# A change to a kernel

A Trainium2 kernel in raw Bass. Each change is traced through the code before it is run; then its result is given, and at the end why.

## The inputs

The reference program's inputs, by name, type and shape:

~~~text
x: float32 [64, 64, 512]
itok_B_0_6: int32 [64]
L0_cond_W: float32 [512, 512]
L0_cond_A: float32 [8, 16, 512]
L0_cond_Bm: float32 [8, 512, 16]
L0_cond_scalings: float32 [8]
L0_ffn_Wsh_up: float32 [2, 512, 256]
L0_ffn_Wsh_down: float32 [2, 256, 512]
L0_ffn_Wrt_up: float32 [16, 512, 256]
L0_ffn_Wrt_down: float32 [16, 256, 512]
L0_ffn_W_router: float32 [512, 16]
~~~

## The kernel

This version passes the check below. Parts that the changes do not touch are left out, as marked.

~~~python
from contextlib import ExitStack
import concourse.bass as bass
from concourse import mybir
F32 = mybir.dt.float32
BF16 = mybir.dt.bfloat16
F16 = mybir.dt.float16
I32 = mybir.dt.int32
U32 = mybir.dt.uint32
ALU = mybir.AluOpType
ACT = mybir.ActivationFunctionType
AX_X = mybir.AxisListType.X
RMAX = bass.bass_isa.ReduceOp.max
P = 128
B, S, H = 64, 64, 512
TOK = B * S
HK = H // P
D = 256
DM = D // P
E_SH, E_RT = 2, 16
K_TOP = 2
N_AD, RANK = 8, 16
AR = N_AD * RANK
assert AR == P
CHUNK = 256
NT = CHUNK // P
NB = CHUNK // S
NC = TOK // CHUNK
TT = TOK // P
EM = E_SH * DM
EARLY = 6
LATE = NC - EARLY
NJ = (TOK * K_TOP + E_RT * (P - 1)) // P
NJ += NJ % 2
GRP = 8
NG = TT // GRP * K_TOP
WU, WD = HK * D, DM * H
UP_HI, UP_LO, DN_HI, DN_LO = 0, WU, 2 * WU, 2 * WU + WD
WE = 2 * (WU + WD)
SPLITS = 2 * (E_RT + 1)
A_HALF = NC // 2
SCALED = SH_UP, SH_DN, RT_UP, RT_DN, C_EARLY, C_ALL = range(6)
SH_FIRST, SH_REST, ROUTED = range(3)
EXP_ONE = 1 << 23
TOP = 14
BIAS = 127
HEAD = 2 * (TOP + 1) + H.bit_length() - 1 - (TOP + 1)
assert EARLY == NC - EARLY - 4 and EARLY <= A_HALF and NC % 4 == 0 and NC == E_RT and EM == HK and NG == 8
def adaln_moe_kernel(nc, xT, x_rows, idx, WT, AT, BmT, scal, sh_up, sh_dn, rt_w, w_r, out):
    ctx = ExitStack()
    with ctx:
        def sb(name, shape, dt=F32):
            return ctx.enter_context(nc.sbuf_tensor(name, shape, dt))
        def sem(name):
            return ctx.enter_context(nc.semaphore(name))
        def sems(name, n=2):
            return [sem(f"{name}{s}") for s in range(n)]
        xc_dram = nc.dram_tensor("xc_dram", [TOK, H], F32, kind="Internal").ap()
        xcT_dram = nc.dram_tensor("xcT_dram", [NC, P, HK * CHUNK], F32, kind="Internal").ap()
        s_dram = nc.dram_tensor("s_dram", [TOK, H], F32, kind="Internal").ap()
        r_dram = nc.dram_tensor("r_dram", [NJ * P, H], F32, kind="Internal").ap()
        shw = sb("shw", [P, E_SH, WE], F16)
        rtw = sb("rtw", [P, E_RT + 1, WE], F16)
        def arrived(e):
            return rtw[:, bass.ds(e, 1), :].rearrange("p a n -> p (a n)").bitcast(F32)
# ... lines 65 to 77 left out
        def carve(sizes):
            at, views = 0, []
            for shape, dt in sizes:
                n = 1
                for d in shape:
                    n *= d
                words = n * (4 if dt is F32 else 2) // 4
                v = region[:, at:at + words]
                at += words
# ... lines 87 to 101 left out
        late = rtw[:].rearrange("p e n -> p (e n)").bitcast(F32)
        assert (NC + 4 * K_TOP) * NT * H <= E_RT * WE // 2
        def sum_rows(c, n=1):
            return late[:, bass.ds(c * NT * H, n * NT * H)].rearrange("p (t h) -> p t h", h=H)
        def routed_row(slot, r, t):
            at = ((NC + slot * K_TOP + r) * NT + t) * H
            return late[:, at:at + H]
        ident = sb("ident", [P, P])
        lower = sb("lower", [P, P], BF16)
        ones = sb("ones", [P, P], BF16)
        iota_p = sb("iota_p", [P, P], F16)
        iota_j = sb("iota_j", [P, NJ], F16)
        iota_e = sb("iota_e", [P, E_RT])
        tok_no = sb("tok_no", [P, TT])
        part_i = sb("part_i", [P, 1], I32)
        part_f = sb("part_f", [P, 1])
        ad_i = sb("ad_i", [P, 1], I32)
        ad_f = sb("ad_f", [P, 1])
        sc_col = sb("sc_col", [P, 1])
        idx_b = sb("idx_b", [P, B], I32)
        mask = sb("mask", [P, B])
        lg = sb("lg", [P, TT, E_RT])
        lg_c = [sb(f"lg_c{s}", [P, NT, E_RT]) for s in range(2)]
        best_c = [sb(f"best_c{s}", [P, NT, 8]) for s in range(2)]
        best_i_c = [sb(f"best_i_c{s}", [P, NT, 8], U32) for s in range(2)]
        best = sb("best", [P, TT, K_TOP])
        zsum = sb("zsum", [P, TT])
        gate = sb("gate", [P, K_TOP, TT])
        chosen = sb("chosen", [P, K_TOP, TT])
        oh = [sb(f"oh{r}", [P, TT, E_RT], BF16) for r in range(K_TOP)]
        oh_sum = sb("oh_sum", [P, TT, E_RT], BF16)
        cnt_i = sb("cnt_i", [P, E_RT], I32)
        tiles_i = sb("tiles_i", [P, E_RT], I32)
        tiles_f = sb("tiles_f", [P, E_RT])
        end_t = [sb(f"end_t{s}", [P, E_RT]) for s in range(2)]
        start_s = sb("start_s", [P, E_RT])
        pos_f = sb("pos_f", [P, K_TOP, TT])
        pos = sb("pos", [P, K_TOP, TT], I32)
# ... lines 140 to 147 left out
        lot_max = sb("lot_max", [P, 2, E_RT])
        c_chunk = sb("c_chunk", [P, NC])
        largest = sb("largest", [P, len(SCALED)])
        largest_all = sb("largest_all", [P, len(SCALED)])
# ... lines 152 to 156 left out
        def col(v, n):
            return v[:, n:n + 1]
        slot_idx = [sb(f"slot_idx{s}", [P, 1], I32) for s in range(2)]
        row_idx = [sb(f"row_idx{s}", [P, K_TOP, NT], I32) for s in range(4)]
        bank = [ctx.enter_context(nc.psum_tensor(f"bank{i}", [P, 512], F32)) for i in range(8)]
        XA, COND, XPOSE, LOGIT = bank[0], bank[1:3], bank[3:5], bank[5]
        PRE, TOT, INV, TILE_E = bank[6], bank[7], bank[0], bank[5]
        UP, DOWN = bank[1:3], bank[3:5]
        R_XT, R_UP, R_MT, R_DN = [bank[0], bank[5]], bank[6:8], bank[1:3], bank[3:5]
        w_adapters, w_mask, w_cond, w_shared = sem("w_adapters"), sem("w_mask"), sem("w_cond"), sem("w_shared")
        w_loaded = sems("w_loaded", 4)
        lot_max_ready, largest_ready, reduced, scale_ready, un_ready = (
            sem("lot_max_ready"), sem("largest_ready"), sem("reduced"), sem("scale_ready"), sem("un_ready"))
        w_half, w_split, c_chunk_ready = sem("w_half"), sem("w_split"), sem("c_chunk_ready")
        condT_loaded, condT_half, actT_ready = sem("condT_loaded"), sem("condT_half"), sem("actT_ready")
        hid_half, hid_ready = sem("hid_half"), sem("hid_ready")
# ... lines 173 to 186 left out
        up_ready, gelu_ready = sem("up_ready"), sem("gelu_ready")
        down_ready, shared_ready = sem("down_ready"), sem("shared_ready")
        x_loaded, sum_ready = sem("x_loaded"), sem("sum_ready")
        idx_first, idx_ready = sem("idx_first"), sem("idx_ready")
# ... lines 191 to 196 left out
        c_idx_first, c_idx_ready, e_idx_first, e_idx_ready = (
            sem("c_idx_first"), sem("c_idx_ready"), sem("e_idx_first"), sem("e_idx_ready"))
        y_loaded, e_loaded, c_r_loaded = sems("y_loaded"), sem("e_loaded"), sems("c_r_loaded", 4)
        half_weighed, weighed, e_half_weighed, e_weighed = (
            sem("half_weighed"), sem("weighed"), sem("e_half_weighed"), sem("e_weighed"))
        out_stored, e_stored = sem("out_stored"), sem("e_stored")
        block = ctx.enter_context(nc.Block())
        def flat(ap):
            return ap.rearrange("p k t -> p (k t)")
        def chunk_rows(dram, c):
            return dram[bass.ds(c * CHUNK, CHUNK), :].rearrange("(t p) h -> p t h", p=P)
        def chunk_T(dram, c):
            return dram[bass.ds(c, 1)].rearrange("a p n -> p (a n)")
        def tile_rows(dram, n):
            return dram[bass.ds(n * P, P), :]
        def condT_of(first=False):
            return tmp[:] if first else condT_in
        def by_block(v):
            return v.rearrange("p (k t) -> p k t", k=HK)
        @block.sync
        def _(sp):
            sp.dma_start(at_, AT).then_inc(w_adapters, 16)
            sp.dma_start(flat(act_in[0][:]), chunk_T(xT, 0)).then_inc(act_loaded[0], 16)
            sp.dma_start(sc_col[:], scal).then_inc(w_mask, 16)
            sp.dma_start(idx_b[:], idx.partition_broadcast(P)).then_inc(w_mask, 16)
            for dst, src in ((wt, WT), (bmt, BmT), (wr, w_r)):
# ... lines 223 to 228 left out
            def cond_chunk(i, s, more):
                c = 2 * i + s
                if more:
                    sp.wait_ge(act_used, c + 1)
                    sp.dma_start(flat(act_in[s][:]), chunk_T(xT, c + 2)).then_inc(act_loaded[s], 16)
                sp.wait_ge(rows_ready, NT * c + NT)
                sp.dma_start(chunk_rows(xc_dram, c), rows[s][:]).then_inc(rows_stored[s], 16)
                sp.wait_ge(condT_ready, NT * c + NT)
                sp.dma_start(chunk_T(xcT_dram, c), flat(hid[s][:])).then_inc(condT_stored[s], 16)
            with sp.Fori(0, E_RT // 4 - 1) as i:
                for s in range(2):
                    cond_chunk(i, s, True)
                    if s:
                        sp.wait_ge(w_split, 2)
# ... lines 243 to 246 left out
            with sp.Fori(E_RT // 4 - 1, A_HALF - 1) as i:
                for s in range(2):
                    cond_chunk(i, s, True)
            def load_condT(c, first=False):
                sp.dma_start(condT_of(first), chunk_T(xcT_dram, c)).then_inc(condT_loaded, 16)
            def load_x(c):
                sp.dma_start(xres, chunk_rows(x_rows, c)).then_inc(x_loaded, 16)
            sp.wait_ge(condT_stored[0], 16)
            load_condT(0, first=True)
            cond_chunk(A_HALF - 1, 0, False)
            sp.wait_ge(w_split, SPLITS)
            sp.wait_ge(condT_half, 1)
            sp.wait_ge(condT_stored[1], 16)
            load_condT(1)
            load_x(0)
            cond_chunk(A_HALF - 1, 1, False)
            for s in range(2):
                sp.wait_ge(condT_stored[s], 16 * A_HALF)
            def next_condT(c):
                sp.wait_ge(actT_ready, c + 2)
                load_condT(c + 2)
            next_condT(0)
            for c in range(EARLY):
                if c + 1 < EARLY:
                    next_condT(c + 1)
                sp.wait_ge(sum_ready, c + 1)
                sp.dma_start(chunk_rows(s_dram, c), rows[c % 2][:]).then_inc(rows_stored[c % 2], 16)
                if c + 1 < EARLY:
                    load_x(c + 1)
            with sp.Fori(0, NJ // 2) as i:
                for s in range(2):
                    j = 2 * i + s
                    sp.wait_ge(rrow_ready, j + 1)
                    sp.dma_start(tile_rows(r_dram, j), rrow[s]).then_inc(rrow_stored[s], 16)
            def load_y(c, s):
                sp.dma_start(sum_rows(c), chunk_rows(x_rows, c)).then_inc(y_loaded[s], 16)
            def late_loads(i, s):
                next_condT(2 * i + s)
                sp.wait_ge(y_loaded[s], 16 * (i - EARLY // 2 + 1))
                load_y(2 * i + s + 2, s)
            def store_sums(c):
                sp.wait_ge(shared_ready, NT * c + NT)
                sp.dma_start(chunk_rows(out, c), sum_rows(c)).then_inc(out_stored, 16)
            sp.wait_ge(r_dn_ready, NJ)
            for s in range(2):
                load_y(EARLY + s, s)
            late_loads(EARLY // 2, 0)
            for s in range(2):
                sp.wait_ge(rows_stored[s], 16 * (A_HALF + EARLY // 2))
            sp.dma_start(sum_rows(0, EARLY), s_dram[0:EARLY * CHUNK, :].rearrange("(t p) h -> p t h", p=P)).then_inc(e_loaded, 16)
            late_loads(EARLY // 2, 1)
            store_sums(EARLY)
            with sp.Fori(EARLY // 2 + 1, A_HALF - 1) as i:
                for s in range(2):
                    late_loads(i, s)
                    store_sums(2 * i + s - 1)
            sp.wait_ge(e_weighed, EARLY)
            sp.dma_start(out[0:EARLY * CHUNK, :].rearrange("(t p) h -> p t h", p=P), sum_rows(0, EARLY)).then_inc(e_stored, 16)
            for c in range(NC - 3, NC):
                store_sums(c)
            sp.wait_ge(out_stored, 16 * LATE)
            sp.wait_ge(e_stored, 16)
        @block.gpsimd
        def _(pool):
            def iota(dst, n):
                nc.gpsimd.iota(dst, [[1, n]], base=0, channel_multiplier=0,
                               allow_small_or_imprecise_dtypes=True).then_inc(iotas, 1)
            nc.gpsimd.iota(part_i[:], [[0, 1]], base=0, channel_multiplier=1).then_inc(iotas, 1)
            iota(iota_p[:], P)
            iota(iota_j[:], NJ)
            iota(iota_e[:], E_RT)
            nc.gpsimd.iota(tok_no[:], [[P, TT]], base=-TOK // 2, channel_multiplier=1,
                           allow_small_or_imprecise_dtypes=True).then_inc(iotas, 1)
            nc.gpsimd.memset(ident[:], 0.0).then_inc(masks, 1)
            nc.gpsimd.memset(ones[:], 1.0).then_inc(masks, 1)
# ... lines 322 to 327 left out
            def reduce_max(n, a, b):
                pool.wait_ge(largest_ready, n)
                nc.gpsimd.partition_all_reduce(largest_all[:, a:b], largest[:, a:b], P, RMAX).then_inc(reduced, 1)
            reduce_max(1, SH_UP, RT_UP)
            reduce_max(2, RT_UP, C_ALL)
            def add_x(i, s):
                c = 2 * i + s
                pool.wait_ge(shared_ready, NT * c + NT)
                pool.wait_ge(x_loaded, 16 * (c + 1))
                nc.gpsimd.tensor_tensor(rows[s][:], rows[s][:], xres, ALU.add).then_inc(sum_ready, 1)
            def low_condT(c):
                pool.wait_ge(condT_half, c + 1)
                nc.gpsimd.tensor_tensor(actT[c % 2][:, 1], by_block(condT_of(c == 0)), actT[c % 2][:, 0],
                                        ALU.subtract).then_inc(actT_ready, 1)
            def low_hid(c):
                pool.wait_ge(hid_half, c + 1)
                nc.gpsimd.tensor_tensor(hidT[c % 2][:, 1], by_block(tmp[:]), hidT[c % 2][:, 0],
                                        ALU.subtract).then_inc(hid_ready, 1)
            low_condT(0)
            low_condT(1)
            reduce_max(3, C_ALL, C_ALL + 1)
            for c in range(EARLY - 1):
                low_hid(c)
                low_condT(c + 2)
                if c:
                    add_x((c - 1) // 2, (c - 1) % 2)
            pool.wait_ge(sorted_ready, 1)
            for s in range(2):
                pool.wait_ge(rows_stored[s], 16 * A_HALF)
            def gather(i, s, first):
                j = 2 * i + s
                copied = idx_first if first else idx_ready
                if not first:
                    pool.wait_ge(xgT_psum, j - 1)
                nc.gpsimd.tensor_copy(slot_idx[s][:], tok[:, bass.ds(j, 1)]).then_inc(copied, 1)
                pool.wait_ge(sorted_ready, 1)
                pool.wait_ge(copied, j + 1 if first else j - 1)
                nc.gpsimd.indirect_dma_start(
                    out=xg[s], out_offset=None, in_=xc_dram,
                    in_offset=bass.IndirectOffsetOnAxis(ap=slot_idx[s][:].bitcast(U32), axis=0),
                ).then_inc(xg_loaded[s], 16)
            for s in range(2):
                gather(0, s, True)
            low_hid(EARLY - 1)
            low_condT(EARLY + 1)
            add_x((EARLY - 2) // 2, (EARLY - 2) % 2)
            for s in range(2):
                gather(1, s, False)
            add_x((EARLY - 1) // 2, (EARLY - 1) % 2)
            with pool.Fori(2, NJ // 2) as i:
                for s in range(2):
                    gather(i, s, False)
            def gather_back(c, slot, n, first_copied, copied, used=None):
                if used is None:
                    copied, before = first_copied, n + 1
                else:
                    before = n - 1
                    pool.wait_ge(used, before)
                nc.gpsimd.tensor_copy(row_idx[slot][:], pos[:, :, bass.ds(c * NT, NT)]).then_inc(copied, 1)
                pool.wait_ge(sorted_ready, 1)
                pool.wait_ge(copied, before)
                for r in range(K_TOP):
                    for t in range(NT):
                        nc.gpsimd.indirect_dma_start(
                            out=routed_row(slot, r, t), out_offset=None, in_=r_dram,
                            in_offset=bass.IndirectOffsetOnAxis(ap=row_idx[slot][:, r, t:t + 1].bitcast(U32), axis=0),
                        ).then_inc(c_r_loaded[slot], 16)
            def gather_late(c, s, used=None):
                gather_back(c, s, c - EARLY, c_idx_first, c_idx_ready, used)
            def gather_early(k, s, used=None):
                gather_back(k, 2 + s, k, e_idx_first, e_idx_ready, used)
# ... lines 399 to 405 left out
            with pool.Fori(EARLY // 2 + 1, A_HALF - 2) as i:
                for s in range(2):
                    gather_late(2 * i + s, s, weighed)
                    gather_early(2 * i + s - EARLY, s, e_weighed)
            for c in range(NC - 4, NC):
                gather_late(c, c % 2, weighed)
        @block.scalar
        def _(act):
            def high(dst, src, n):
                nc.scalar.activation(dst, src, ACT.Copy, scale=col(scale, n).bitcast(F32)).then_inc(w_half, 1)
            def high_routed(e):
                act.wait_ge(w_split, 2 * e + 1)
                high(rtw[:, bass.ds(e, 1), UP_HI:UP_HI + WU].rearrange("p a n -> p (a n)"), arrived(e + 1)[:, 0:WU], RT_UP)
                act.wait_ge(w_split, 2 * e + 2)
                high(rtw[:, bass.ds(e, 1), DN_HI:DN_HI + WD].rearrange("p a n -> p (a n)"), arrived(e + 1)[:, WU:], RT_DN)
            def high_condT(c, s, n=C_ALL, early=False):
                act.wait_ge(condT_loaded, 16 * (c + 1))
                if early and c < 2:
                    act.wait_ge(act_used, NC - 1 + c)
                else:
                    act.wait_ge(up_ready, EM * c - EM)
                src, by = condT_of(early and c == 0), col(scale, n).bitcast(F32)
                last = nc.scalar.activation(actT[s][:, 0], by_block(src), ACT.Copy, scale=by)
                if early:
                    last = nc.scalar.activation(src, src, ACT.Copy, scale=by)
                last.then_inc(condT_half, 1)
            def cond_rows(i, s, first=False):
                c = 2 * i + s
                if not first:
                    act.wait_ge(rows_stored[s], 16 * i)
                    act.wait_ge(c_chunk_ready, c - 1)
                for t in range(NT):
                    act.wait_ge(cond_ready, NT * c + t + 1)
                    nc.scalar.copy(rows[s][:, t, :], COND[t][:]).then_inc(rows_ready, 1)
            for s in range(2):
                cond_rows(0, s, first=True)
            act.wait_ge(scale_ready, 1)
            high(shw[:, :, UP_HI:UP_HI + WU], arrived(0).rearrange("p (e n) -> p e n", e=E_SH), SH_UP)
# ... lines 444 to 448 left out
            with act.Fori(A_HALF // 2, A_HALF - 1) as i:
                for s in range(2):
                    for n in range(2):
                        high_routed(4 * i - NC + 2 * s + n)
                    cond_rows(i, s)
            for s in range(2):
                for n in range(2):
                    high_routed(E_RT - 4 + 2 * s + n)
                if s:
                    high_condT(0, 0, C_EARLY, early=True)
                cond_rows(A_HALF - 1, s)
            def gelus(c, s, n=SH_REST, early=False):
                if early and c == 0:
                    act.wait_ge(actT_ready, 1)
                else:
                    act.wait_ge(hid_ready, c)
                for em in range(EM):
                    act.wait_ge(up_ready, EM * c + em + 1)
                    nc.scalar.activation(tmp[:, em * CHUNK:(em + 1) * CHUNK], UP[em % 2][:, 0:CHUNK], ACT.Gelu,
                                         scale=col(un_up, n)).then_inc(gelu_ready, 1)
                if early and c < 2:
                    act.wait_ge(condT_stored[s], 16 * A_HALF)
                else:
                    act.wait_ge(down_ready, NT * c - NT)
                act.wait_ge(gelu_ready, EM * c + EM)
                last = nc.scalar.activation(hidT[s][:, 0], by_block(tmp[:]), ACT.Copy, scale=col(to_mid, n))
                if early:
                    last = nc.scalar.activation(tmp[:], tmp[:], ACT.Copy, scale=col(to_mid, n))
                last.then_inc(hid_half, 1)
            def shared_rows(c):
                i, s, n = c // 2, c % 2, SH_FIRST
                act.wait_ge(rows_stored[s], 16 * (A_HALF + i))
                for t in range(NT):
                    act.wait_ge(down_ready, NT * c + t + 1)
                    nc.scalar.activation(rows[s][:, t, :], DOWN[t][:], ACT.Copy, scale=col(un_dn, n)).then_inc(shared_ready, 1)
            act.wait_ge(un_ready, 1)
            high_condT(1, 1, C_EARLY, early=True)
            act.wait_ge(c_chunk_ready, NC)
            for c in range(EARLY):
                gelus(c, c % 2, SH_FIRST, early=True)
                if c + 2 == EARLY:
                    act.wait_ge(scale_ready, 3)
                high_condT(c + 2, c % 2, C_EARLY if c + 2 < EARLY else C_ALL, early=True)
                if c:
                    shared_rows(c - 1)
                if c == 2:
                    act.wait_ge(shifted_ready, 1)
                    nc.scalar.activation(lg[:], lg[:], ACT.Exp)
                    nc.scalar.activation(best[:, :, 1:2], best[:, :, 1:2], ACT.Exp).then_inc(exp_ready, 1)
            act.wait_ge(un_ready, 3)
            def r_gelu(j, s):
                act.wait_ge(r_up_ready, j + 1)
                nc.scalar.activation(mid[s], R_UP[s][:, 0:D], ACT.Gelu, scale=col(un_up, ROUTED)).then_inc(r_gelu_ready, 1)
            def r_high(j, s):
                act.wait_ge(xgT_psum, j + 1)
                nc.scalar.activation(xgT[s][:, 0], R_XT[s][:].rearrange("p (k t) -> p k t", k=HK), ACT.Copy,
                                     scale=col(scale, C_ALL).bitcast(F32)).then_inc(xgT_half, 1)
            def r_rows(j, i, s, first=False):
                if not first:
                    act.wait_ge(rrow_stored[s], 16 * i)
                act.wait_ge(r_dn_ready, j + 1)
                nc.scalar.activation(rrow[s], R_DN[s][:], ACT.Copy, scale=col(un_dn, ROUTED)).then_inc(rrow_ready, 1)
            def r_step(j, i, s, first=False):
                r_gelu(j, s)
                r_high(j + 2, s)
                if not (first and j == 0):
                    r_rows(j - 1, i - 1 + s, 1 - s, first and j < 3)
            for s in range(2):
                r_high(s, s)
            shared_rows(EARLY - 1)
            for j in range(4):
                r_step(j, j // 2, j % 2, first=True)
            with act.Fori(2, NJ // 2 - 1) as i:
                for s in range(2):
                    r_step(2 * i + s, i, s)
            for j in range(NJ - 2, NJ):
                r_gelu(j, j % 2)
                r_rows(j - 1, (j - 1) // 2, (j - 1) % 2)
            r_rows(NJ - 1, NJ // 2 - 1, 1)
            def late_step(c, s):
                high_condT(c + 2, s)
                gelus(c + 1, 1 - s)
            gelus(EARLY, 0)
            for s in range(2):
                late_step(EARLY + s, s)
            with act.Fori(EARLY // 2 + 1, A_HALF - 1) as i:
                for s in range(2):
                    late_step(2 * i + s, s)
            gelus(NC - 1, 1)
        @block.vector
        def _(dve):
            steps = [0]
            def link(ins):
                steps[0] += 1
                ins.then_inc(v_step, 1)
                dve.wait_ge(v_step, steps[0])
# ... lines 545 to 548 left out
            link(nc.vector.tensor_copy(part_f[:], part_i[:]))
            link(nc.vector.tensor_scalar(mask[:], idx_b[:], ad_f[:], sc_col[:], ALU.is_equal, ALU.mult))
            def mask_xa(c, s):
                dve.wait_ge(xa_ready, c + 1)
                nc.vector.tensor_tensor(
                    xam[s][:].rearrange("p (b t) -> p b t", b=NB), XA[:, 0:CHUNK].rearrange("p (b t) -> p b t", b=NB),
                    mask[:, bass.ds(c * NB, NB)].unsqueeze(2).to_broadcast([P, NB, S]), ALU.mult,
                ).then_inc(xam_ready, 1)
            def cond_T(c, i, s, first=False):
                if not first:
                    dve.wait_ge(condT_stored[s], 16 * i)
                for t in range(NT):
                    dve.wait_ge(xpose_ready, NT * c + t + 1)
                    nc.vector.tensor_copy(hid[s][:, :, t * P:(t + 1) * P],
                                          XPOSE[t][:].rearrange("p (k t) -> p k t", k=HK)).then_inc(condT_ready, 1)
# ... lines 564 to 577 left out
            def row_max(c, s):
                dve.wait_ge(rows_ready, NT * c + NT)
                nc.vector.tensor_reduce(c_chunk[:, bass.ds(c, 1)], rows[s][:].rearrange("p t h -> p (t h)"), AX_X, ALU.max,
                                        apply_absolute_value=True).then_inc(c_chunk_ready, 1)
            def lot_maxima(i, s):
                for r in (2 * s, 2 * s + 1):
                    e = 4 * i + r
                    dve.wait_ge(w_loaded[r], 16 * (i + 1))
                    nc.vector.tensor_reduce(lot_max[:, :, bass.ds(e, 1)].rearrange("p u a -> p (u a)"),
                                            arrived(e + 1).rearrange("p (u n) -> p u n", u=2), AX_X, ALU.max,
                                            apply_absolute_value=True).then_inc(lot_max_ready, 1)
            def scales(n, a, b):
                dve.wait_ge(reduced, n)
                link(nc.vector.tensor_scalar(expo[:, a:b], largest_all[:, a:b].bitcast(I32), 255 * EXP_ONE, None, ALU.bitwise_and))
                link(nc.vector.tensor_scalar(neg_expo[:, a:b], expo[:, a:b], float(30 * EXP_ONE), -1.0, ALU.max, ALU.mult))
                link(nc.vector.tensor_scalar(unscale[:, a:b], neg_expo[:, a:b], -1.0, float(-TOP * EXP_ONE), ALU.mult, ALU.add))
                nc.vector.tensor_scalar(scale[:, a:b], neg_expo[:, a:b], float((TOP + 2 * BIAS) * EXP_ONE), None,
                                        ALU.add).then_inc(scale_ready, 1)
            def result_scales(n, c, up, dn):
                link(nc.vector.tensor_tensor(col(un_up, n), col(unscale, c).bitcast(F32), col(unscale, up).bitcast(F32), ALU.mult))
                nc.vector.tensor_scalar(col(to_mid, n).bitcast(I32), col(un_up, n).bitcast(I32), -1.0,
                                        float((2 * BIAS - HEAD) * EXP_ONE), ALU.mult, ALU.add)
                nc.vector.scalar_tensor_tensor(col(un_dn, n), col(un_up, n), float(1 << HEAD), col(unscale, dn).bitcast(F32),
                                               ALU.mult, ALU.mult).then_inc(un_ready, 1)
            def low(dst, src, n, hi, half):
                dve.wait_ge(w_half, half)
                nc.vector.scalar_tensor_tensor(dst, src, col(scale, n).bitcast(F32), hi, ALU.mult, ALU.subtract).then_inc(w_split, 1)
            def low_routed(e):
                def part(at):
                    return rtw[:, bass.ds(e, 1), at:at + WU].rearrange("p a n -> p (a n)")
                low(part(UP_LO), arrived(e + 1)[:, 0:WU], RT_UP, part(UP_HI), 2 * e + 3)
                low(part(DN_LO), arrived(e + 1)[:, WU:], RT_DN, part(DN_HI), 2 * e + 4)
            def end_chunk(c, i, s, first=False):
                cond_T(c, i, s, first)
                top(c, s)
            def search_step(i, s, first=False):
                mask_xa(2 * i + s, s)
                row_max(2 * i + s - 1, 1 - s)
                lot_maxima(i, s)
                end_chunk(2 * i + s - 1, i - 1 + s, 1 - s, first)
# ... lines 618 to 620 left out
            nc.vector.tensor_reduce(col(largest, SH_DN), spare, AX_X, ALU.max,
                                    apply_absolute_value=True).then_inc(largest_ready, 1)
            lot_maxima(0, 0)
            search_step(0, 1, first=True)
# ... lines 625 to 629 left out
            with dve.Fori(2, A_HALF // 2) as i:
                for s in range(2):
                    search_step(i, s)
            dve.wait_ge(c_chunk_ready, EARLY)
            dve.wait_ge(lot_max_ready, E_RT)
            nc.vector.tensor_reduce(largest[:, RT_UP:RT_DN + 1], lot_max[:], AX_X, ALU.max)
            nc.vector.tensor_reduce(col(largest, C_EARLY), c_chunk[:, 0:EARLY], AX_X, ALU.max).then_inc(largest_ready, 1)
            scales(2, RT_UP, C_ALL)
            result_scales(SH_FIRST, C_EARLY, SH_UP, SH_DN)
# ... lines 639 to 647 left out
            top(NC - 1, 1)
            dve.wait_ge(top_ready, NC)
            for r in range(K_TOP):
                link(nc.vector.tensor_tensor(oh[r][:], iota_e[:].unsqueeze(1).to_broadcast([P, TT, E_RT]),
                                             chosen[:, r, :].unsqueeze(2).to_broadcast([P, TT, E_RT]), ALU.is_equal))
            nc.vector.tensor_tensor(oh_sum[:], oh[0][:], oh[1][:], ALU.add).then_inc(onehot_ready, 1)
            row_max(NC - 1, 1)
            dve.wait_ge(c_chunk_ready, NC)
            nc.vector.tensor_reduce(col(largest, C_ALL), c_chunk[:], AX_X, ALU.max).then_inc(largest_ready, 1)
            link(nc.vector.tensor_tensor(lg[:], lg[:], best[:, :, 0:1].to_broadcast([P, TT, E_RT]), ALU.subtract))
            nc.vector.tensor_tensor(best[:, :, 1:2], best[:, :, 1:2], best[:, :, 0:1], ALU.subtract).then_inc(shifted_ready, 1)
# ... lines 659 to 689 left out
            link(nc.vector.tensor_copy(lo_f[:], lo_i[:]))
            scales(3, C_ALL, C_ALL + 1)
            result_scales(SH_REST, C_ALL, SH_UP, SH_DN)
            result_scales(ROUTED, C_ALL, RT_UP, RT_DN)
            def places(i, first=False):
                for s in range(2):
                    if not first:
                        dve.wait_ge(place_used, 2 * i + s - 1)
                    for n in range(GRP):
                        at = bass.ds(i * GRP + n, 1)
                        nc.vector.tensor_scalar(in_part[s][:, n, :], iota_p[:], lo_f[:, s, at], None, ALU.is_equal)
                        last = nc.vector.tensor_scalar(in_val[s][:, n, :], iota_j[:], hi_f[:, s, at], tok_no[:, at],
                                                       ALU.is_equal, ALU.mult)
                    last.then_inc(place_ready, 1)
            places(0, first=True)
            with dve.Fori(1, NG // 2) as i:
                places(i)
# ... lines 707 to 711 left out
            def low_xgT(j, s):
                dve.wait_ge(xgT_half, j + 1)
                nc.vector.scalar_tensor_tensor(xgT[s][:, 1], R_XT[s][:].rearrange("p (k t) -> p k t", k=HK),
                                               col(scale, C_ALL).bitcast(F32), xgT[s][:, 0], ALU.mult, ALU.subtract).then_inc(xgT_ready, 1)
            def split_midT(j, s):
                dve.wait_ge(midT_psum, j + 1)
                src = R_MT[s][:, 0:D].rearrange("p (m t) -> p m t", m=DM)
                nc.vector.tensor_scalar(midT[s][:, 0], src, col(to_mid, ROUTED), None, ALU.mult).then_inc(midT_half, 1)
                dve.wait_ge(midT_half, j + 1)
                nc.vector.scalar_tensor_tensor(midT[s][:, 1], src, col(to_mid, ROUTED), midT[s][:, 0],
                                               ALU.mult, ALU.subtract).then_inc(midT_ready, 1)
# ... lines 723 to 733 left out
            link(nc.vector.tensor_tensor(gate[:, 1, :], gate[:, 0, :], best[:, :, 1], ALU.mult))
            def low_condT(c, s):
                dve.wait_ge(condT_half, c + 1)
                nc.vector.scalar_tensor_tensor(actT[s][:, 1], by_block(condT_in), col(scale, C_ALL).bitcast(F32),
                                               actT[s][:, 0], ALU.mult, ALU.subtract).then_inc(actT_ready, 1)
            def low_hid(c, s):
                dve.wait_ge(hid_half, c + 1)
                nc.vector.scalar_tensor_tensor(hidT[s][:, 1], by_block(tmp[:]), col(to_mid, SH_REST),
                                               hidT[s][:, 0], ALU.mult, ALU.subtract).then_inc(hid_ready, 1)
            def add_routed(c, r, slot, signal):
                for t in range(NT):
                    y = sum_rows(c)[:, t, :]
                    last = nc.vector.scalar_tensor_tensor(y, routed_row(slot, r, t), gate[:, r, bass.ds(c * NT + t, 1)], y,
                                                          ALU.mult, ALU.add)
                last.then_inc(signal, 1)
            def weigh(c, slot, m, n, half, done):
                dve.wait_ge(c_r_loaded[slot], K_TOP * NT * 16 * m)
                add_routed(c, 0, slot, half)
                dve.wait_ge(half, n)
                add_routed(c, 1, slot, done)
            def weigh_late(i, s):
                m = i - EARLY // 2 + 1
                dve.wait_ge(y_loaded[s], 16 * m)
                weigh(2 * i + s, s, m, 2 * i + s - EARLY + 1, half_weighed, weighed)
            def add_shared(c):
                dve.wait_ge(weighed, c - EARLY + 1)
                for t in range(NT):
                    dve.wait_ge(down_ready, NT * c + t + 1)
                    y = sum_rows(c)[:, t, :]
                    nc.vector.scalar_tensor_tensor(y, DOWN[t][:], col(un_dn, SH_REST), y, ALU.mult, ALU.add).then_inc(shared_ready, 1)
            low_hid(EARLY, 0)
            for s in range(2):
                if s:
                    add_shared(EARLY)
                low_condT(EARLY + s + 2, s)
                low_hid(EARLY + s + 1, 1 - s)
                weigh_late(EARLY // 2, s)
            with dve.Fori(EARLY // 2 + 1, A_HALF - 1) as i:
                for s in range(2):
                    c = 2 * i + s
                    add_shared(c - 1)
                    low_condT(c + 2, s)
                    dve.wait_ge(e_loaded, 16)
                    weigh(c - EARLY - 2, 2 + s, i - EARLY // 2, c - EARLY - 1, e_half_weighed, e_weighed)
                    low_hid(c + 1, 1 - s)
                    weigh_late(i, s)
            add_shared(NC - 3)
            low_hid(NC - 1, 1)
            weigh_late(A_HALF - 1, 0)
            add_shared(NC - 2)
            weigh_late(A_HALF - 1, 1)
            add_shared(NC - 1)
        @block.tensor
        def _(pe):
            mm = nc.tensor.matmul
            def cond_products(c, i, s, first=False):
                pe.wait_ge(act_loaded[s], 16 * (i + 1))
                if not first:
# ... lines 792 to 797 left out
                for t in range(NT):
                    if not first:
                        pe.wait_ge(rows_ready, NT * c - NT + t + 1)
                    for k in range(HK):
                        last = mm(COND[t][:], act_in[s][:, k, t * P:(t + 1) * P], wt[:, k, :], start=(k == 0), stop=False)
                last.then_inc(act_used, 1)
            def adapter_products(c, s):
                pe.wait_ge(xam_ready, c + 1)
                for t in range(NT):
                    mm(COND[t][:], xam[s][:, t * P:(t + 1) * P], bmt, start=False, stop=True).then_inc(cond_ready, 1)
            def cond_transposes(c, s, first=False):
                for t in range(NT):
                    pe.wait_ge(rows_ready, NT * c + t + 1)
                    if not first:
                        pe.wait_ge(condT_ready, NT * c - NT + t + 1)
                    for k in range(HK):
                        last = nc.tensor.transpose(XPOSE[t][:, k * P:(k + 1) * P], rows[s][:, t, k * P:(k + 1) * P], ident[:])
                    last.then_inc(xpose_ready, 1)
            def router_products(c, s, first=False):
                pe.wait_ge(condT_ready, NT * c + NT)
                if not first:
                    pe.wait_ge(logit_copied, c)
                for t in range(NT):
                    for k in range(HK):
                        last = mm(LOGIT[:, t * E_RT:(t + 1) * E_RT], hid[s][:, k, t * P:(t + 1) * P], wr[:, k, :],
                                  start=(k == 0), stop=(k == HK - 1))
                last.then_inc(logit_ready, 1)
            def cond_step(c, i, s, first=False):
                cond_products(c, i, s)
                cond_transposes(c - 1, 1 - s, first)
                adapter_products(c, s)
                router_products(c - 1, 1 - s, first)
            pe.wait_ge(w_adapters, 16)
            pe.wait_ge(consts, 2)
            cond_products(0, 0, 0, first=True)
            adapter_products(0, 0)
            cond_step(1, 0, 1, first=True)
            with pe.Fori(1, A_HALF) as i:
                cond_step(2 * i, i, 0)
                cond_step(2 * i + 1, i, 1)
            cond_transposes(NC - 1, 1)
            router_products(NC - 1, 1)
            PASSES = ((0, 0), (0, 1), (1, 0))
            def prefix_products():
                pe.wait_ge(onehot_ready, 1)
                mm(PRE[:], lower[:], oh_sum[:].rearrange("p t e -> p (t e)"), start=True, stop=True)
                mm(TOT[:], ones[:], oh_sum[:].rearrange("p t e -> p (t e)"), start=True, stop=True).then_inc(prefix_ready, 1)
            def tile_expert_product():
                pe.wait_ge(tile_col_ready, 1)
                mm(TILE_E[0:1, 0:NJ + 2], tile_col[:], ident[:, 0:NJ + 2], start=True, stop=True).then_inc(tile_row_ready, 1)
            def inversion_products(g):
                pe.wait_ge(place_ready, g + 1)
                for n in range(GRP):
                    last = mm(INV[:, 0:NJ], in_part[g % 2][:, n, :], in_val[g % 2][:, n, :],
                              start=(g == 0 and n == 0), stop=(g == NG - 1 and n == GRP - 1))
                last.then_inc(place_used, 1)
            def shared_up(i, s, first=False):
                c = 2 * i + s
                pe.wait_ge(actT_ready, c + 1)
                for em in range(EM):
                    e, m = em // DM, em % DM
                    if not (first and em < 2):
                        pe.wait_ge(gelu_ready, EM * c + em - 1)
                    for k in range(HK):
                        for n, (wp, xp) in enumerate(PASSES):
                            w0 = (UP_HI, UP_LO)[wp] + k * D + m * P
                            last = mm(UP[em % 2][:, 0:CHUNK], shw[:, e, w0:w0 + P], actT[s][:, xp, k, :],
                                      start=(k == 0 and n == 0), stop=(k == HK - 1 and n == 2))
                    last.then_inc(up_ready, 1)
            def shared_down(i, s, first=False):
                c = 2 * i + s
                pe.wait_ge(hid_ready, c + 1)
                for t in range(NT):
                    if not first:
                        pe.wait_ge(shared_ready, NT * c - NT + t + 1)
                    for em in range(EM):
                        for n, (xp, wp) in enumerate(PASSES):
                            w0 = (DN_HI, DN_LO)[wp] + em % DM * H
                            last = mm(DOWN[t][:], hidT[s][:, xp, em, t * P:(t + 1) * P], shw[:, em // DM, w0:w0 + H],
                                      start=(em == 0 and n == 0), stop=(em == EM - 1 and n == 2))
                    last.then_inc(down_ready, 1)
            pe.wait_ge(w_split, 2)
            pe.wait_ge(rows_ready, TT)
            shared_up(0, 0, first=True)
            prefix_products()
            shared_up(0, 1)
            shared_down(0, 0, first=True)
            tile_expert_product()
            shared_up(1, 0)
            inversion_products(0)
            inversion_products(1)
            shared_down(0, 1)
            inversion_products(2)
            inversion_products(3)
            shared_up(1, 1)
            inversion_products(4)
            inversion_products(5)
            shared_down(1, 0)
            inversion_products(6)
            inversion_products(7)
            shared_up(2, 0)
            shared_down(1, 1)
            shared_up(2, 1)
            shared_down(2, 0)
            def r_transpose_x(j, i, s, first=False):
                pe.wait_ge(xg_loaded[s], 16 * (i + 1))
                if not first:
                    pe.wait_ge(xgT_ready, j - 1)
                for k in range(HK):
                    last = nc.tensor.transpose(R_XT[s][:, k * P:(k + 1) * P], xg[s][:, k * P:(k + 1) * P], ident[:])
                last.then_inc(xgT_psum, 1)
            def r_experts(i):
                return nc.values_load_multi_w_load_instructions(
                    tile_e[0:1, bass.ds(i, 1), 0:3].rearrange("p a m -> p (a m)"), engines=(mybir.EngineType.PE,), min_val=0, max_val=E_RT - 1,
                    skip_runtime_bounds_check_because="a count of experts, cut off at the last one by the vector engine")[1]
            def r_up(j, s, e, first=False):
                pe.wait_ge(xgT_ready, j + 1)
                if not first:
                    pe.wait_ge(r_gelu_ready, j - 1)
                for k in range(HK):
                    for n, (xp, wp) in enumerate(PASSES):
                        w0 = (UP_HI, UP_LO)[wp] + k * D
                        last = mm(R_UP[s][:, 0:D], xgT[s][:, xp, k, :], rtw[:, bass.ds(e, 1), w0:w0 + D].rearrange("p a d -> p (a d)"),
                                  start=(k == 0 and n == 0), stop=(k == HK - 1 and n == 2))
                last.then_inc(r_up_ready, 1)
            def r_transpose_mid(j, s, first=False):
                pe.wait_ge(r_gelu_ready, j + 1)
                if not first:
                    pe.wait_ge(midT_ready, j - 1)
                for m in range(DM):
                    last = nc.tensor.transpose(R_MT[s][:, m * P:(m + 1) * P], mid[s][:, m * P:(m + 1) * P], ident[:])
                last.then_inc(midT_psum, 1)
            def r_down(j, s, e, first=False):
                pe.wait_ge(midT_ready, j + 1)
                if not first:
                    pe.wait_ge(rrow_ready, j - 1)
                for m in range(DM):
                    for n, (xp, wp) in enumerate(PASSES):
                        w0 = (DN_HI, DN_LO)[wp] + m * H
                        last = mm(R_DN[s][:], midT[s][:, xp, m, :], rtw[:, bass.ds(e, 1), w0:w0 + H].rearrange("p a h -> p (a h)"),
                                  start=(m == 0 and n == 0), stop=(m == DM - 1 and n == 2))
                last.then_inc(r_dn_ready, 1)
            pe.wait_ge(w_split, SPLITS)
            pe.wait_ge(sorted_ready, 1)
            pe.wait_ge(gelu_ready, EM * EARLY)
            def r_pair(i, first=False, more=2):
                e = r_experts(i)
                for s in range(2):
                    j = 2 * i + s
                    r_transpose_mid(j, s, first and i == 0)
                    if s == 0 or more:
                        r_up(j + 1, 1 - s, e[s + 1], first and i == 0 and s == 0)
                    if more > s:
                        r_transpose_x(j + 3, i + 1 + s, 1 - s)
                    if first and i == 0 and s == 0:
                        pe.wait_ge(shared_ready, NT * EARLY)
                    r_down(j, s, e[s], first and i == 0)
            for s in range(2):
                r_transpose_x(s, 0, s, first=True)
            shared_down(2, 1)
            r_up(0, 0, r_experts(0)[0], first=True)
            r_transpose_x(2, 1, 0)
            for i in range(2):
                r_pair(i, first=True)
            with pe.Fori(2, NJ // 2 - 2) as i:
                r_pair(i)
            r_pair(NJ // 2 - 2, more=1)
            r_pair(NJ // 2 - 1, more=0)
            shared_up(EARLY // 2, 0)
            pe.wait_ge(rrow_ready, NJ)
            with pe.Fori(EARLY // 2, A_HALF - 1) as i:
                shared_up(i, 1)
                shared_down(i, 0)
                shared_up(i + 1, 0)
                shared_down(i, 1)
            shared_up(A_HALF - 1, 1)
            shared_down(A_HALF - 1, 0)
            shared_down(A_HALF - 1, 1)
def kernel(x, itok_B_0_6, L0_cond_W, L0_cond_A, L0_cond_Bm, L0_cond_scalings, L0_ffn_Wsh_up, L0_ffn_Wsh_down,
           L0_ffn_Wrt_up, L0_ffn_Wrt_down, L0_ffn_W_router):
# ... lines 978 to 980 left out
    def blocks(w, e, k, n):
        return np.ascontiguousarray(np.asarray(w).reshape(e, k, P, n).transpose(2, 0, 1, 3))
    x = np.asarray(x)
    a = np.asarray(L0_cond_A).reshape(AR, H)
    arrays = {
        "xT": np.ascontiguousarray(x.reshape(NC, CHUNK, HK, P).transpose(0, 3, 2, 1)).reshape(NC, P, HK * CHUNK),
        "x_rows": np.ascontiguousarray(x.reshape(TOK, H)),
        "idx": np.asarray(itok_B_0_6),
# ... lines 989 to 1000 left out
    args = [nc.dram_tensor(name, v.shape, mybir.dt.from_np(v.dtype), kind="ExternalInput").ap()
            for name, v in arrays.items()]
    out = nc.dram_tensor("out", [TOK, H], F32, kind="ExternalOutput").ap()
# ... lines 1004 to 1007 left out
~~~

## The check

Each version is built for the chip and then run in the instruction-level simulator with its race detector on. The run must end, and the outputs must be finite and agree with the reference within bounds. A version can fail by a data race, a semaphore race, a deadlock, NaN or inf, wrong values, a read of memory that it has not written, or a refusal by the build. The simulator fills memory that was never written with NaN and refuses most reads of bytes that still belong to an earlier tile.

## Change 1, to the kernel above

~~~diff
--- before.py
+++ after.py
@@ -118,6 +118,7 @@
         ad_i = sb("ad_i", [P, 1], I32)
         ad_f = sb("ad_f", [P, 1])
         sc_col = sb("sc_col", [P, 1])
+        warm = sb("warm", [P, 1])
         idx_b = sb("idx_b", [P, B], I32)
         mask = sb("mask", [P, B])
         lg = sb("lg", [P, TT, E_RT])
@@ -285,6 +286,7 @@
                 sp.wait_ge(y_loaded[s], 16 * (i - EARLY // 2 + 1))
                 load_y(2 * i + s + 2, s)
             def store_sums(c):
+                sp.wait_ge(weighed, c - EARLY + 1)
                 sp.wait_ge(shared_ready, NT * c + NT)
                 sp.dma_start(chunk_rows(out, c), sum_rows(c)).then_inc(out_stored, 16)
             sp.wait_ge(r_dn_ready, NJ)
@@ -346,11 +348,12 @@
             low_condT(0)
             low_condT(1)
             reduce_max(3, C_ALL, C_ALL + 1)
-            for c in range(EARLY - 1):
+            for c in range(EARLY - 2):
                 low_hid(c)
                 low_condT(c + 2)
                 if c:
                     add_x((c - 1) // 2, (c - 1) % 2)
+            low_hid(EARLY - 2)
             pool.wait_ge(sorted_ready, 1)
             for s in range(2):
                 pool.wait_ge(rows_stored[s], 16 * A_HALF)
@@ -368,12 +371,14 @@
                 ).then_inc(xg_loaded[s], 16)
             for s in range(2):
                 gather(0, s, True)
+            low_condT(EARLY)
+            add_x((EARLY - 3) // 2, (EARLY - 3) % 2)
             low_hid(EARLY - 1)
-            low_condT(EARLY + 1)
             add_x((EARLY - 2) // 2, (EARLY - 2) % 2)
             for s in range(2):
                 gather(1, s, False)
             add_x((EARLY - 1) // 2, (EARLY - 1) % 2)
+            low_condT(EARLY + 1)
             with pool.Fori(2, NJ // 2) as i:
                 for s in range(2):
                     gather(i, s, False)
@@ -483,12 +488,15 @@
                     nc.scalar.activation(rows[s][:, t, :], DOWN[t][:], ACT.Copy, scale=col(un_dn, n)).then_inc(shared_ready, 1)
             act.wait_ge(un_ready, 1)
             high_condT(1, 1, C_EARLY, early=True)
-            act.wait_ge(c_chunk_ready, NC)
+            nc.scalar.activation(warm[:], sc_col[:], ACT.Gelu)
             for c in range(EARLY):
                 gelus(c, c % 2, SH_FIRST, early=True)
                 if c + 2 == EARLY:
                     act.wait_ge(scale_ready, 3)
-                high_condT(c + 2, c % 2, C_EARLY if c + 2 < EARLY else C_ALL, early=True)
+                if c < EARLY - 1:
+                    high_condT(c + 2, c % 2, C_EARLY if c + 2 < EARLY else C_ALL, early=True)
+                if c == 1:
+                    act.wait_ge(c_chunk_ready, NC)
                 if c:
                     shared_rows(c - 1)
                 if c == 2:
@@ -516,6 +524,7 @@
             for s in range(2):
                 r_high(s, s)
             shared_rows(EARLY - 1)
+            high_condT(EARLY + 1, 1, early=True)
             for j in range(4):
                 r_step(j, j // 2, j % 2, first=True)
             with act.Fori(2, NJ // 2 - 1) as i:
@@ -755,19 +764,24 @@
                 m = i - EARLY // 2 + 1
                 dve.wait_ge(y_loaded[s], 16 * m)
                 weigh(2 * i + s, s, m, 2 * i + s - EARLY + 1, half_weighed, weighed)
-            def add_shared(c):
-                dve.wait_ge(weighed, c - EARLY + 1)
+            def add_shared(c, first=False):
+                if first:
+                    dve.wait_ge(y_loaded[0], 16)
+                else:
+                    dve.wait_ge(weighed, c - EARLY + 1)
                 for t in range(NT):
                     dve.wait_ge(down_ready, NT * c + t + 1)
                     y = sum_rows(c)[:, t, :]
                     nc.vector.scalar_tensor_tensor(y, DOWN[t][:], col(un_dn, SH_REST), y, ALU.mult, ALU.add).then_inc(shared_ready, 1)
             low_hid(EARLY, 0)
-            for s in range(2):
-                if s:
-                    add_shared(EARLY)
-                low_condT(EARLY + s + 2, s)
-                low_hid(EARLY + s + 1, 1 - s)
-                weigh_late(EARLY // 2, s)
+            low_condT(EARLY + 2, 0)
+            low_hid(EARLY + 1, 1)
+            add_shared(EARLY, first=True)
+            dve.wait_ge(shared_ready, NT * EARLY + NT)
+            weigh_late(EARLY // 2, 0)
+            low_condT(EARLY + 3, 1)
+            low_hid(EARLY + 2, 0)
+            weigh_late(EARLY // 2, 1)
             with dve.Fori(EARLY // 2 + 1, A_HALF - 1) as i:
                 for s in range(2):
                     c = 2 * i + s
@@ -836,7 +850,6 @@
                 cond_step(2 * i, i, 0)
                 cond_step(2 * i + 1, i, 1)
             cond_transposes(NC - 1, 1)
-            router_products(NC - 1, 1)
             PASSES = ((0, 0), (0, 1), (1, 0))
             def prefix_products():
                 pe.wait_ge(onehot_ready, 1)
@@ -879,23 +892,24 @@
             pe.wait_ge(w_split, 2)
             pe.wait_ge(rows_ready, TT)
             shared_up(0, 0, first=True)
+            router_products(NC - 1, 1)
+            shared_up(0, 1)
             prefix_products()
-            shared_up(0, 1)
             shared_down(0, 0, first=True)
+            shared_up(1, 0)
             tile_expert_product()
-            shared_up(1, 0)
+            shared_down(0, 1)
             inversion_products(0)
             inversion_products(1)
-            shared_down(0, 1)
+            shared_up(1, 1)
             inversion_products(2)
             inversion_products(3)
-            shared_up(1, 1)
+            shared_down(1, 0)
             inversion_products(4)
             inversion_products(5)
-            shared_down(1, 0)
+            shared_up(2, 0)
             inversion_products(6)
             inversion_products(7)
-            shared_up(2, 0)
             shared_down(1, 1)
             shared_up(2, 1)
             shared_down(2, 0)
~~~

### Trace

1. Hunks, in order.
- `warm`, a new [P, 1] F32 SBUF tensor.
- `store_sums`: an added wait on `weighed`.
- GpSimd: the loop is shortened to c=0..3 and `low_hid(4)` stands alone. `low_condT(6)` and `add_x(3)` move behind `gather(0, s)`, and `low_condT(7)` moves behind `add_x(5)`.
- ScalarE: `c_chunk_ready >= 16` moves from before the early loop to c=1. A Gelu is added from `sc_col` into `warm`. `high_condT(7)` leaves the loop and follows `shared_rows(5)`.
- VectorE: `add_shared(6)` now precedes `weigh_late(3, 0)`, waiting on `y_loaded[0]` instead of `weighed`.
- TensorE: `router_products(15)` (bank 5) moves behind `shared_up(0)`. Prefix (banks 6, 7), tile (bank 5) and inversion (bank 0) products move among the shared ones.

2. `warm`: 4 bytes a partition, or little more if padded. The source `sc_col` is filled by a DMA on `w_mask`, which ScalarE never visibly awaits. Is the read ordered? VectorE's `mask` instruction already reads `sc_col`. It feeds `mask_xa`, `xam_ready`, `adapter_products`, `cond_ready` and then `cond_rows` on ScalarE, all earlier than the Gelu. The w_mask wait itself lies in left-out VectorE lines. SBUF to SBUF on ScalarE is legal, and nobody reads `warm`.

3. Moved `c_chunk_ready` wait. It protects `rows[s]` from being overwritten while `row_max` reads it. The first early writer is `shared_rows(0)`, called at c=1, now right behind the wait. `gelus(0)` writes `tmp` and `hidT[0]`, not `rows`. `tmp` already held condT 0, and `act.wait_ge(actT_ready, 1)` covers GpSimd's reading of it. For `un_up`, `un_ready >= 1` remains.

4. Does `gelus` overwrite what `router_products(15)` reads? That call reads `hid[1]` and `wr`. `hidT[s]` and `hid[s]` are both 4096 bytes, and the `condT_stored[s]` wait suggests an overlay (carving partly left out). `hidT[1]` is written by `gelus(1)` only after `up_ready` 5..8, from `shared_up(1)`, which TensorE issues after the router products. The Trainium skill (TensorE page) says matmuls start and complete in program order, so `hid[1]` is finished with. `hidT[0]` overlays chunk 14's `hid[0]`, whose router products were in `cond_step(15)`.

5. Banks. `shared_up(0)` uses banks 1 and 2 after `rows_ready >= 32`. `shared_down(0)` overwrites XPOSE banks 3 and 4. The router products' wait `condT_ready >= 32` still comes earlier on TensorE. TILE_E reuses LOGIT after `tile_col_ready`, which follows `top(15)` on VectorE. INV is one group over g=0..7, and no other product in the stretch touches bank 0, so interleaving clears no bits there.

6. Cycle between TensorE, ScalarE, GpSimd and VectorE at the start? `shared_up(0)` needs `actT_ready` 1 and, for em=2 and 3, `gelu_ready` 1 and 2. `gelus(0)` needs `actT_ready` 1 and `un_ready` 1, the latter issued in VectorE's middle. Neither needs the router. Then the router gives `logit_ready` 16, VectorE reaches `row_max(15)` and `largest_ready` 3, and GpSimd passes `reduce_max(3)` and does `low_hid(0)`. `shared_up(1)` at em=2 needs `gelu_ready` 5, so `gelus(1)`, so `hid_ready` 1, which is that `low_hid(0)`. `row_max(15)` does not need the prefix products that now follow. Closed.

7. Next trips. ScalarE c=1: `high_condT(3)` needs `up_ready` 8 and `condT_loaded` 64, whose load needs `actT_ready` 3. `shared_rows(0)` needs `down_ready` 2, reached after prefix. `shared_up(2)` needs `gelu_ready` 10, hence `hid_ready` 2 from `low_hid(1)`. The tile product needs VectorE's column. Could that column wait for `exp_ready`, which follows `shared_rows(1)` and so `shared_down(1)`? The tile product also preceded `shared_down(1)` in the passing order, with the VectorE code unchanged, so such a wait would already have been a cycle. The inversions now come later than `shared_down(1)`, which only loosens that side.

8. Middle trip, c=4. `shared_up(4)` needs `actT_ready` 5 and `gelu_ready` 18. `gelus(4)` needs `hid_ready` 4 from GpSimd c=3. `high_condT(6)` needs `scale_ready` 3, `up_ready` 20 and `condT_loaded` 112. Sync issues that load at c=3 after `actT_ready` 6 and `sum_ready` 3, both from the shortened loop. `shared_rows(3)` needs `down_ready` 8. Inversions 6 and 7 stand before it and VectorE's `places` need only `place_used`.

9. GpSimd now waits for `sorted_ready` before `low_condT(6)` and `add_x(3)`. Does anything before sorting need these? Sorting needs inversion 7, placed after `shared_up(4)`, which needs neither. `shared_up(5)` needs `actT_ready` 6 and `hid_ready` 5, and `low_hid(4)` is deliberately ahead of the wait. `shared_rows(4)` needs `rows_stored[0]` 160, from `sum_ready` 3.

10. The tail. After `gather(0)`: `low_condT(6)` gives `actT_ready` 7, `add_x(3)` gives `sum_ready` 4. Sync stores chunk 3, reaches c=4 and loads condT 7. `low_hid(5)` has `hid_half` 6, since ScalarE c=5 skips `high_condT(7)`. `gather(1)` waits for `xgT_psum` 1 and 2, from gather 0. ScalarE: `r_high(0)`, `r_high(1)`, `shared_rows(5)` (`down_ready` 12, `rows_stored[1]` 160), then `high_condT(7)` with `condT_loaded` 128 and `up_ready` 24. `add_x(5)` needs `shared_ready` 12, then `low_condT(7)` gives `actT_ready` 8. No circle. The default n is `C_ALL`, as the old call had for c+2=7.

11. `condT_in` now stays live beside the routed phase. Does a routed view overlay it? `carve` is partly left out. In the old order xg and xgT of tiles 0 and 1, and mid of tile 0, were already unordered against `low_condT(7)`, so they must be apart. `rrow` stores could be in flight at the load of condT 8. No printed line shows `midT` sharing those bytes. The later load of condT 8 waits for `actT_ready` 8.

12. Late part. `add_shared(6)` reads `sum_rows(6)` after `y_loaded[0] >= 16`; the second load into that semaphore is for chunk 8. It needs `down_ready` 14: `shared_down(6)` stands behind `shared_up(7)`, which needs `gelus(7)`, which needs `hid_ready` 7 from `low_hid(6)`. `low_condT(8)` and `low_hid(7)` precede the add, and `hid_half` 8 needs only `down_ready` 12. Same-engine read-after-write: VectorE waits `shared_ready >= 14` before `weigh_late(3, 0)`, so both halves of `y` have landed.

13. Then `low_condT(9)`: `condT_half` 10 needs `condT_loaded` 160 (`actT_ready` 9) and `up_ready` 32. `low_hid(8)` needs `down_ready` 14 and `shared_up(8)`, with `actT_ready` 9. The loop at i=4 starts with `weighed` 2, as before. No bank is lost: `shared_down(7)` waits `shared_ready` 13 and 14.

14. Stores. Chunk 6 is now finished by weighing, so `shared_ready` 14 alone would be too early; the added `weighed >= 1` covers it. The increment sits on the second t only, the form `e_weighed` already uses before a DMA. At c=7 and c=15 it asks 2 and 10, both reached before `add_shared(c)`.

15. Forecast: no fault found. The riskiest new access is the store of chunk 6 after the swapped additions, closed by `sp.wait_ge(weighed, c - EARLY + 1)`, with `dve.wait_ge(shared_ready, NT * EARLY + NT)` between the two updates. The remaining doubt is the unseen carving in step 11.

Verdict before the run: it passes the check (chance of passing: 86 in 100).

### Result

The version passed the check.

## Why change 1 passed

A near version deadlocked:

~~~text
DeadlockException: Deadlock detected!
simulate(): machine quiescent with 59 timeline(s) still parked — deadlock:
  core 0 I-1122: parked on SemWait { wait: SyncWait { sync_type: semaphore, id: 115, ant_name: Some("c_chunk_ready"), wait_mode: sem_ge_imm, wait_value: Some(16), wait_reg: None }, receive_overhead_ns: 4 }
  core 0 I-2124: parked on SemWait { wait: SyncWait { sync_type: semaphore, id: 140, ant_name: Some("logit_ready"), wait_mode: sem_ge_imm, wait_value: Some(16), wait_reg: None }, receive_overhead_ns: 7 }
[cut]
~~~

From that version to this one:

~~~diff
--- before.py
+++ after.py
@@ -490,5 +490,4 @@
             high_condT(1, 1, C_EARLY, early=True)
             nc.scalar.activation(warm[:], sc_col[:], ACT.Gelu)
-            act.wait_ge(c_chunk_ready, NC)
             for c in range(EARLY):
                 gelus(c, c % 2, SH_FIRST, early=True)
@@ -497,4 +496,6 @@
                 if c < EARLY - 1:
                     high_condT(c + 2, c % 2, C_EARLY if c + 2 < EARLY else C_ALL, early=True)
+                if c == 1:
+                    act.wait_ge(c_chunk_ready, NC)
                 if c:
                     shared_rows(c - 1)
~~~

The riskiest point is the move of `router_products(NC - 1, 1)` behind `shared_up(0, 0, first=True)`. That `shared_up` needs `gelu_ready` 1 and 2 at em=2 and 3, so `gelus(0)` must run without anything that depends on the router.

In the near version `act.wait_ge(c_chunk_ready, NC)` stood before the early loop. ScalarE then held `gelus(0)` until 16. The sixteenth increment comes from `row_max(NC - 1, 1)`, behind `top(NC - 1, 1)` on VectorE. The message shows both ends: one instruction parked on `c_chunk_ready` 16, one on `logit_ready` 16. The second is likely VectorE's wait in `top`, whose body is left out. The increment to `logit_ready` 16 comes from the router products, behind the `shared_up(0)` that waits for `gelus(0)`. That closes the cycle.

Here the wait sits under `if c == 1`, before `shared_rows(0)`, the first early overwrite of `rows`. By then `gelus(1)` has passed `hid_ready` 1. `low_hid(0)` gives it only after `reduce_max(3, C_ALL, C_ALL + 1)`, and that maximum follows VectorE's own wait for `c_chunk_ready` 16. So `rows` stays protected and the wait cannot block. In the kernel before the change, the early wait was harmless because the router products preceded `shared_up(0)`. The deciding rule, that each engine's stream stops at an unmet wait, is read from the code and the message.

The trace in hindsight. The forecast was right. Step 6 decided it: `shared_up(0)` needs `gelu_ready` 1 and 2, `gelus(0)` needs nothing from the router, and `low_hid(0)` follows `reduce_max(3)`. Step 3 supplied the other half, that `shared_rows(0)` is the first early writer of `rows`. Recounted, no conclusion is false, but step 10 gives a wrong reason: `low_hid(5)` gets `hid_half` 6 from `gelus(5)`, which stands before the place of `high_condT(7)` in the loop in both orders, so skipping that call is not what provides it. Step 2 rested on VectorE's unprinted `w_mask` wait. Steps 4 and 11 rested on the partly unprinted carving, and step 7 argued around the unprinted sorting code. The pass settles these for the simulator, including the `warm` read and the bytes shared with `condT_in`. A chip run of either version is not run.

To carry over. When products that feed another engine's chain are moved behind work that waits on a third engine, follow that third engine's waits back to the moved products. Place a buffer guard just before the first overwrite it protects, and check that it is already reachable there.
